# Reordered setup, a shrinking top-8 edge selection with a new completeness check, and a new engine order around each layer's start and each block step

A Trainium2 kernel in raw Bass, reviewed for correctness before it was run.

## The reference

~~~python
import numpy as np
import jax
import jax.numpy as jnp
def _softmax(x, axis=-1):
    return jax.nn.softmax(x, axis=axis)
def _gelu(x):
    return jax.nn.gelu(x, approximate=True)
def _silu(x):
    return jax.nn.silu(x)
def _sigmoid(x):
    return jax.nn.sigmoid(x)
def _layernorm(x, axis=-1, eps=1e-05):
    m = jnp.mean(x, axis=axis, keepdims=True)
    v = jnp.var(x, axis=axis, keepdims=True)
    return (x - m) / jnp.sqrt(v + eps)
def _scatter_add(tgt, idx, src, axis=0):
    return tgt.at[idx].add(src)
def _segment_sum(src, seg, n):
    return jax.ops.segment_sum(src, seg, n)
kernel_name = 'mk_gnn_resnorm_d1_gnn_r32_bd027d'
def setup_inputs(seed: int=0):
    np.random.seed(seed)
    _w = jnp.asarray
    def _rec_inputs():
        import jax
        import jax.numpy as jnp
        _gk = jax.random.key(seed)
        x = -0.000202 + 1 * jax.random.normal(jax.random.fold_in(_gk, 1), (50000, 128), jnp.float32)
        _s = jax.random.randint(jax.random.fold_in(_gk, 2), (12500,), 0, 50000, jnp.int32)
        _d = jax.random.randint(jax.random.fold_in(_gk, 3), (12500,), 0, 50000, jnp.int32)
        _loop = jnp.arange(50000, dtype=jnp.int32)
        src = jnp.concatenate([_s, _d, _loop])
        dst = jnp.concatenate([_d, _s, _loop])
        _o = jnp.argsort(dst, stable=True)
        src = src[_o]
        dst = dst[_o]
        return (x, src, dst)
    x, src, dst = _rec_inputs()
    def _L0_gnn_setup():
        import jax, jax.numpy as jnp
        import numpy as np
        NUM_LAYERS = 4
        HIDDEN = 128
        N_NODES = 50000
        N_EDGES = 25000
        def _gru_cell(inp, h, w_ih, w_hh, b_ih, b_hh):
            gi = inp @ w_ih.T + b_ih
            gh = h @ w_hh.T + b_hh
            i_r, i_z, i_n = jnp.split(gi, 3, axis=-1)
            h_r, h_z, h_n = jnp.split(gh, 3, axis=-1)
            r = jax.nn.sigmoid(i_r + h_r)
            z = jax.nn.sigmoid(i_z + h_z)
            n = jnp.tanh(i_n + r * h_n)
            return (1.0 - z) * n + z * h
        key = jax.random.key(seed)
        ks = jax.random.split(key, 8)
        s = 1.0 / np.sqrt(HIDDEN)
        node_embed = jax.random.normal(ks[0], (N_NODES, HIDDEN), dtype=jnp.float32)
        edge_index = jax.random.randint(ks[1], (2, N_EDGES), 0, N_NODES, dtype=jnp.int64)
        weight = jax.random.normal(ks[2], (NUM_LAYERS, HIDDEN, HIDDEN), dtype=jnp.float32) * s
        w_ih = jax.random.normal(ks[3], (3 * HIDDEN, HIDDEN), dtype=jnp.float32) * s
        w_hh = jax.random.normal(ks[4], (3 * HIDDEN, HIDDEN), dtype=jnp.float32) * s
        b_ih = jax.random.normal(ks[5], (3 * HIDDEN,), dtype=jnp.float32) * s
        b_hh = jax.random.normal(ks[6], (3 * HIDDEN,), dtype=jnp.float32) * s
        return {'node_embed': node_embed, 'edge_index': edge_index, 'weight': weight, 'w_ih': w_ih, 'w_hh': w_hh, 'b_ih': b_ih, 'b_hh': b_hh}
    _L0_gnn_all = _L0_gnn_setup()
    _L0_gnn_in = {k: v for k, v in _L0_gnn_all.items() if k in ('weight', 'w_ih', 'w_hh', 'b_ih', 'b_hh')}
    del _L0_gnn_all
    return {'x': x, 'src': src, 'dst': dst, 'L0_gnn_weight': _L0_gnn_in['weight'], 'L0_gnn_w_ih': _L0_gnn_in['w_ih'], 'L0_gnn_w_hh': _L0_gnn_in['w_hh'], 'L0_gnn_b_ih': _L0_gnn_in['b_ih'], 'L0_gnn_b_hh': _L0_gnn_in['b_hh']}
def reference(x, src, dst, L0_gnn_weight, L0_gnn_w_ih, L0_gnn_w_hh, L0_gnn_b_ih, L0_gnn_b_hh):
    import jax
    import jax.numpy as jnp
    def _L0_gnn_ref(node_embed, edge_index, weight, w_ih, w_hh, b_ih, b_hh):
        import jax, jax.numpy as jnp
        import numpy as np
        NUM_LAYERS = 4
        HIDDEN = 128
        N_NODES = 50000
        N_EDGES = 25000
        def _gru_cell(inp, h, w_ih, w_hh, b_ih, b_hh):
            gi = inp @ w_ih.T + b_ih
            gh = h @ w_hh.T + b_hh
            i_r, i_z, i_n = jnp.split(gi, 3, axis=-1)
            h_r, h_z, h_n = jnp.split(gh, 3, axis=-1)
            r = jax.nn.sigmoid(i_r + h_r)
            z = jax.nn.sigmoid(i_z + h_z)
            n = jnp.tanh(i_n + r * h_n)
            return (1.0 - z) * n + z * h
        src = edge_index[0]
        dst = edge_index[1]
        n_nodes = node_embed.shape[0]
        x = node_embed
        for l in range(NUM_LAYERS):
            m = x @ weight[l]
            agg = jax.ops.segment_sum(m[src], dst, num_segments=n_nodes)
            x = _gru_cell(agg, x, w_ih, w_hh, b_ih, b_hh)
        return x + node_embed
    edge_index = jnp.stack([src, dst])
    x = _layernorm(x + _L0_gnn_ref(x, edge_index, L0_gnn_weight, L0_gnn_w_ih, L0_gnn_w_hh, L0_gnn_b_ih, L0_gnn_b_hh), axis=-1)
    return x
_drawn_inputs = setup_inputs
def setup_inputs(seed=0):
    import zlib
    import numpy as np
    out = dict(_drawn_inputs(seed))
    spreads = {}
    factors = {}
    for name, (base, spread) in spreads.items():
        noise = np.random.default_rng([zlib.crc32(name.encode()), seed]).standard_normal(out[name].shape)
        drawn = base * np.exp(spread * noise) if base else spread * noise
        out[name] = jnp.asarray(drawn.astype(out[name].dtype))
    for name, factor in factors.items():
        out[name] = (out[name] * factor).astype(out[name].dtype)
    return out
~~~

## The kernel before

This version passed the check below.

Parts that the change does not touch are left out, as marked.

~~~python
from contextlib import ExitStack
import concourse.bass as bass
from concourse import mybir
F32 = mybir.dt.float32
F32R = mybir.dt.float32r
I32 = mybir.dt.int32
ALU = mybir.AluOpType
ACT = mybir.ActivationFunctionType
P = 128
D = 128
ROWS = 100
RPP = 4
BLK = ROWS * RPP
TILES = 2
CAP = TILES * P
RING = 5
CHUNK = 120
WCH = 7
WIN = CHUNK * WCH
EPS = 1e-5
NLAG = 3
V_DIAG = 2
V_ROWS = 10
V_BIAS = 11
V_WEIGHTS = V_BIAS + 1
V_SLOTS = V_WEIGHTS + 9 + 2 * (CAP // 8) - 1 + 3
V_TABLES = V_SLOTS + 1
V_CHECKS = V_TABLES + 3
V_FLAG = V_CHECKS + 1
def build(nc, x, src, dst, weight, w_ih, w_hh, b_ih, b_hh, out):
    N = x.shape[0]
    E = src.shape[0]
    L = weight.shape[0]
    NB = N // BLK
    GROUPS = NB // RING
    EP = NB
    EC = E // EP
    CPR = EC // CHUNK
    NCH = E // CHUNK
    assert NB * BLK == N and GROUPS * RING == NB and EP * EC == E and CPR * CHUNK == EC and NB <= P
    edge_sum = nc.dram_tensor("edge_sum", [N, D], F32, kind="Internal").ap()
    states = [x] + [nc.dram_tensor(f"state_{l}", [N, D], F32, kind="Internal").ap() for l in range(1, L)]
# ... lines 43 to 46 left out
    with ctx:
        def sb(name, shape, dt=F32):
            return ctx.enter_context(nc.sbuf_tensor(name, shape, dt))
        def ps(name, cols):
            return ctx.enter_context(nc.psum_tensor(name, [P, cols], F32))
        def sem(name):
            return ctx.enter_context(nc.semaphore(name))
# ... lines 54 to 138 left out
        pHN = ps("pHN", 512)
        pIN = ps("pIN", 512)
        pO = ps("pO", 1024)
        s_w = sem("weights_loaded")
        s_edges = sem("edges_loaded")
        s_const = sem("constants_made")
        s_wt = sem("weight_transposes_done")
        s_wtc = sem("weight_transposes_copied")
        s_wf = sem("fused_weights_done")
        s_wfc = sem("fused_weights_copied")
        s_v = sem("vector_setup_steps")
        s_bc = sem("row_firsts_broadcast")
        s_win = sem("windows_gathered")
        s_tab = sem("tables_transposed")
        s_load = [sem(f"rows_loaded_{u}") for u in range(RING)]
        s_xld = [sem(f"x_rows_loaded_{u}") for u in range(RING)]
        s_gath = [sem(f"edges_gathered_{u}") for u in range(RING)]
        s_store = [sem(f"rows_stored_{u}") for u in range(RING)]
        s_pH = sem("h_transposed")
        s_hT = sem("h_copied")
        s_hhi = sem("h_high_parts")
        s_hlo = sem("h_low_parts")
        s_ghi = sem("gathered_high_parts")
        s_glo = sem("gathered_low_parts")
        s_ahi = sem("agg_high_parts")
# ... lines 164 to 200 left out
        def blocks(eng, step):
# ... lines 202 to 206 left out
            for u in range(RING):
                step(GROUPS - 1, u, False, u == RING - 1)
        def after(i, u, k=1):
            i, u = i + (u + k) // RING, (u + k) % RING
            return RING * i + u, u, i
# ... lines 212 to 220 left out
        def _(sp):
            sp.dma_start(dst_i[0:EP, :], dst.rearrange("(p j) -> p j", p=EP)).then_inc(s_edges, 16)
            sp.dma_start(src_i[0:EP, :], src.rearrange("(p j) -> p j", p=EP)).then_inc(s_edges, 16)
            sp.wait_ge(s_const, 1)
# ... lines 225 to 241 left out
            def fast_path():
# ... lines 243 to 269 left out
                for u in range(RING):
                    sp.wait_ge(s_store[u], 16 * GROUPS * L)
            def general_path():
                for l in range(L):
# ... lines 274 to 278 left out
                    def edge_row(r, first):
                        if not (first and l == 0):
                            sp.wait_ge(s_esc, 16 * (l * NCH + r))
                            sp.nop(nofuse=True)
                        for arr, to in ((src, e_src), (dst, e_dst)):
# ... lines 284 to 286 left out
                    with sp.Fori(1, NCH) as r:
                        edge_row(r, False)
                    sp.wait_ge(s_esc, 16 * NCH * (l + 1))
                    def one(b, first):
                        if not (first and l == 0):
# ... lines 292 to 299 left out
                sp.wait_ge(s_store[0], 16 * NB * L)
            sp.wait_ge(s_v, V_FLAG)
            flag = sp.value_load(flag_i[0:1, 0:1])
            with sp.If(flag == 0):
# ... lines 304 to 307 left out
        def _(pool):
            nc.gpsimd.memset(nxt_i[:, :], N).then_inc(s_const, 1)
            nc.gpsimd.memset(ones[:, :], 1.0).then_inc(s_const, 1)
            nc.gpsimd.memset(ident[:, :], 0.0).then_inc(s_zero, 1)
            nc.gpsimd.iota(node_of_col[:, :], [[1, RPP], [RPP, ROWS]], base=0, channel_multiplier=0,
                           allow_small_or_imprecise_dtypes=True).then_inc(s_const, 1)
            nc.gpsimd.iota(blk_start[:, :], [[0, 1]], base=0, channel_multiplier=BLK,
                           allow_small_or_imprecise_dtypes=True).then_inc(s_const, 1)
            pool.wait_ge(s_zero, 1)
            nc.gpsimd.affine_select(out=ident[:, :], in_=ident[:, :], compare_op=ALU.not_equal, fill=1.0, base=0,
                                    pattern=[[-1, P]], channel_multiplier=1).then_inc(s_const, 1)
            nc.gpsimd.memset(win_dst[:, :], -1).then_inc(s_zero, 1)
            nc.gpsimd.memset(win_src[:, :], 0).then_inc(s_zero, 1)
            nc.gpsimd.memset(gath[:, :, :, :], 0.0).then_inc(s_zero, 1)
            nc.gpsimd.memset(mhalf[:, :], -0.5).then_inc(s_zero, 1)
            nc.gpsimd.memset(zeros[:, :], 0.0).then_inc(s_zero, 1)
            nc.gpsimd.memset(before[:, :], 1.0).then_inc(s_zero, 1)
            pool.wait_ge(s_zero, 7)
            nc.gpsimd.affine_select(out=before[:, :], in_=before[:, :], compare_op=ALU.is_gt, fill=0.0, base=0,
                                    pattern=[[-1, CHUNK]], channel_multiplier=1).then_inc(s_zero, 1)
            pool.wait_ge(s_v, V_ROWS)
            for m in range(WCH):
                for arr, win in ((dst, win_dst), (src, win_src)):
                    pool.indirect_dma_start(
                        out=win[0:NB, m * CHUNK:(m + 1) * CHUNK], out_offset=None,
                        in_=arr.rearrange("(r j) -> r j", j=CHUNK),
                        in_offset=bass.IndirectOffsetOnAxis(ap=chunk_i[0:NB, m:m + 1], axis=0),
                        bounds_check=NCH - 1, oob_is_err=False).then_inc(s_win, 16)
            last_node = pool.to_reg(N - 1)
            def split_h(l, b, u):
                pool.wait_ge(s_hhi, l * NB + b + 1)
                nc.gpsimd.tensor_tensor(h_lo[:, u, :], hT[:, u, :], h_hi[:, u, :].bitcast(F32),
                                        ALU.subtract).then_inc(s_hlo, 1)
            def root(b, u):
                pool.wait_ge(s_eps, b + 1)
                nc.gpsimd.tensor_tensor(rstd[:, u, :], veps[:, u, :], mhalf[:, :], ALU.pow).then_inc(s_rstd, 1)
            def fast_path():
                for l in range(L):
                    if l:
                        for u in range(RING):
                            pool.wait_ge(s_store[u], 16 * GROUPS * l)
                    def gather(b, u, used):
                        g = l * NB + b
                        if used:
# ... lines 352 to 355 left out
                        pool.nop(nofuse=True)
                        for j in range(TILES):
                            pool.indirect_dma_start(
                                out=gath[:, u, j, :], out_offset=None, in_=states[l],
                                in_offset=bass.IndirectOffsetOnAxis(ap=idx[:, j, u:u + 1], axis=0),
                                bounds_check=last_node, oob_is_err=False).then_inc(s_gath[u], 16)
                    def split_gathered(b, u):
                        pool.wait_ge(s_ghi, l * NB + b + 1)
                        nc.gpsimd.tensor_tensor(g_lo[:, u, :, :], gath[:, u, :, :], g_hi[:, u, :, :].bitcast(F32),
                                                ALU.subtract).then_inc(s_glo, 1)
                    def step(i, u, first, last):
                        if first:
                            for v in range(RING - 1):
                                gather(v, v, l > 0)
                            for v in range(3):
                                split_gathered(v, v)
                                if v < 2:
                                    split_h(l, v, v)
                        if exists(i, u, RING - 1):
                            nb, nu, ni = after(i, u, RING - 1)
                            gather(nb, nu, l > 0 or not isinstance(ni, int) or ni > 0)
                        if exists(i, u, 2):
                            split_h(l, *after(i, u, 2)[:2])
                        if exists(i, u, 3):
                            split_gathered(*after(i, u, 3)[:2])
                        if l == L - 1 and exists_before(i, u, NLAG):
                            root(*after(i, u, -NLAG)[:2])
                    blocks(pool, step)
# ... lines 384 to 386 left out
            def general_path():
                for l in range(L):
                    def edge_row(r, first):
# ... lines 390 to 392 left out
                        for frm, at, to in ((states[l], e_src, e_rows), (edge_sum, e_dst, e_old)):
                            pool.indirect_dma_start(out=to[:, :], out_offset=None, in_=frm,
                                                    in_offset=bass.IndirectOffsetOnAxis(ap=at[:, :], axis=0),
                                                    bounds_check=last_node, oob_is_err=False).then_inc(s_ego[l], 16)
                        pool.wait_ge(s_ev, 5 * (k + 1))
                        pool.nop(nofuse=True)
                        pool.indirect_dma_start(out=edge_sum, in_=e_new[:, :], in_offset=None,
                                                out_offset=bass.IndirectOffsetOnAxis(ap=e_at[:, :], axis=0),
                                                bounds_check=last_node, oob_is_err=False).then_inc(s_esc, 16)
                    edge_row(0, True)
                    with pool.Fori(1, NCH) as r:
                        edge_row(r, False)
                    def one(b, first):
                        split_h(l, b, 0)
                        if l == L - 1:
                            root(b, 0)
                    one_by_one(pool, one)
            pool.wait_ge(s_v, V_FLAG)
            flag = pool.value_load(flag_i[0:1, 0:1])
            with pool.If(flag == 0):
                fast_path()
            with pool.Else():
                general_path()
        @block.tensor
        def _(pe):
            pe.wait_ge(s_w, 5 * 16)
            pe.wait_ge(s_const, 5)
            for l in range(L):
                nc.tensor.transpose(pH[:, l * D:(l + 1) * D], w_in[:, l, :], ident[:, :])
            for c in range(3):
                nc.tensor.transpose(pA[:, c * D:(c + 1) * D], wih_in[:, c, :], ident[:, :])
            for c in range(3):
                last = nc.tensor.transpose(pR[:, c * D:(c + 1) * D], whh_in[:, c, :], ident[:, :])
            last.then_inc(s_wt, 1)
            pe.wait_ge(s_wtc, 3)
            for l, bank in enumerate((pZ, pHN, pIN, pH)):
                nc.tensor.matmul(bank[:, 0:3 * D], wT[:, l, :], wihT[:, :], start=True, stop=True).then_inc(s_wf, 1)
            pe.wait_ge(s_v, V_DIAG)
            for m in range(CPR):
                c = m * P
                last = nc.tensor.matmul(pO[0:NB, c:c + EP], ones[0:EP, 0:NB], diag[0:EP, m, 0:EP], start=True, stop=True)
            last.then_inc(s_bc, 1)
            pe.wait_ge(s_v, V_SLOTS)
            for j in range(TILES):
                nc.tensor.transpose(pA[:, j * NB:(j + 1) * NB], slot_dl[0:NB, j * P:(j + 1) * P], ident[0:NB, 0:NB])
            for j in range(TILES):
                last = nc.tensor.transpose(pA[:, (TILES + j) * NB:(TILES + j + 1) * NB],
                                           slot_src[0:NB, j * P:(j + 1) * P], ident[0:NB, 0:NB])
            last.then_inc(s_tab, 1)
            pe.wait_ge(s_v, V_CHECKS)
            pe.wait_ge(s_wfc, L)
            nc.tensor.matmul(pR[0:1, 0:1], checks[0:NB, :], ones[0:NB, 0:1], start=True, stop=True).then_inc(s_flag, 1)
            def at_least(s, value, start):
                if not start:
                    pe.wait_ge(s, value)
            def turn_h(l, b, u, loads, start):
                g = l * NB + b
                pe.wait_ge(s_load[u], 16 * loads)
                at_least(s_hhi, g, start)
                for k in range(RPP):
# ... lines 453 to 455 left out
            def sum_edges(l, b, u, start):
                g = l * NB + b
                pe.wait_ge(s_glo, g + 1)
                pe.wait_ge(s_sel, g + 1)
                at_least(s_agg, g, start)
                passes = [(part, j) for j in range(TILES) for part in (g_hi, g_lo)]
# ... lines 462 to 465 left out
            def gates(l, b, u, start):
                g = l * NB + b
                pe.wait_ge(s_hlo, g + 1)
                pe.wait_ge(s_alo, g + 1)
                def product(bank, c, sides):
                    passes = []
# ... lines 472 to 487 left out
            def turn_back(l, b, u, start):
                g = l * NB + b
                pe.wait_ge(s_new, g + 1)
                if l == L - 1:
                    if start:
                        pe.wait_ge(s_o, l * NB)
                    else:
                        pe.wait_ge(s_y, b)
                else:
                    at_least(s_o, g, start and l == 0)
                for k in range(RPP):
                    last = nc.tensor.transpose(pO[0:ROWS, k * D:(k + 1) * D], newT[:, u, k * ROWS:(k + 1) * ROWS],
                                               ident[:, :])
                last.then_inc(s_pO, 1)
            def fast_path():
                for l in range(L):
                    def step(i, u, first, last):
                        start = first and l == 0
                        if first:
                            turn_h(l, 0, 0, GROUPS * l + 1, start)
                            sum_edges(l, 0, 0, start)
                            turn_h(l, 1, 1, GROUPS * l + 1, False)
                        if exists(i, u, 2):
                            nb, nu, ni = after(i, u, 2)
                            turn_h(l, nb, nu, GROUPS * l + ni + 1, False)
                        if not last:
                            sum_edges(l, *after(i, u)[:2], False)
                        gates(l, RING * i + u, u, start)
                        if not first:
                            pb, pu, _ = after(i, u, -1)
                            turn_back(l, pb, pu, isinstance(i, int) and pb == 0)
                        if last:
                            turn_back(l, RING * i + u, u, False)
                    blocks(pe, step)
            def general_path():
                for l in range(L):
                    def edge_row(r, first):
                        k = l * NCH + r
                        pe.wait_ge(s_ediag, k + 1)
                        nc.tensor.matmul(pZ[0:CHUNK, 0:CHUNK], ones[0:CHUNK, 0:CHUNK], e_diag[:, :],
                                         start=True, stop=True).then_inc(s_ebc, 1)
                        pe.wait_ge(s_ev, 5 * k + 2)
                        pe.wait_ge(s_ego[l], 2 * 16 * (r + 1))
                        nc.tensor.matmul(pHN[0:CHUNK, 0:D], e_same[:, :], e_rows[:, :],
                                         start=True, stop=True).then_inc(s_esum, 1)
                    edge_row(0, True)
                    with pe.Fori(1, NCH) as r:
                        edge_row(r, False)
                    def one(b, first):
                        start = first and l == 0
                        turn_h(l, b, 0, l * NB + b + 1, start)
                        pe.wait_ge(s_agld, 16 * (l * NB + b + 1))
                        at_least(s_agg, l * NB + b, start)
                        for k in range(RPP):
# ... lines 542 to 546 left out
                    one_by_one(pe, one)
            pe.wait_ge(s_v, V_FLAG)
            flag = pe.value_load(flag_i[0:1, 0:1])
            with pe.If(flag == 0):
# ... lines 551 to 554 left out
        def _(act):
# ... lines 556 to 559 left out
            for l, bank in enumerate((pZ, pHN, pIN, pH)):
                act.wait_ge(s_wf, l + 1)
                nc.scalar.copy(wf_hi[:, l, :], bank[:, 0:3 * D]).then_inc(s_wfc, 1)
            def copy_h(l, b, u):
                act.wait_ge(s_pH, l * NB + b + 1)
                nc.scalar.copy(hT[:, u, :], pH[:, 0:BLK]).then_inc(s_hT, 1)
                nc.scalar.copy(h_hi[:, u, :], pH[:, 0:BLK]).then_inc(s_hhi, 1)
            def high_gathered(l, b, u, gathers):
                act.wait_ge(s_gath[u], 16 * TILES * gathers)
                nc.scalar.copy(g_hi[:, u, :, :].rearrange("p j d -> p (j d)"),
                               gath[:, u, :, :].rearrange("p j d -> p (j d)")).then_inc(s_ghi, 1)
            def high_part(l, b, u):
                act.wait_ge(s_agg, l * NB + b + 1)
                nc.scalar.copy(a_hi[:, u, :], aggT[:, u, :]).then_inc(s_ahi, 1)
            def r_gate(l, b, u):
                act.wait_ge(s_R, l * NB + b + 1)
                nc.scalar.activation(rg[:, :], pR[:, 0:BLK], ACT.Sigmoid, bias=bsum[:, 0:1]).then_inc(s_r, 1)
            def n_and_z(l, b, u):
                g = l * NB + b
                act.wait_ge(s_t2, g + 1)
                nc.scalar.activation(ng[:, :], t2[:, :], ACT.Tanh, bias=bih[:, 2:3]).then_inc(s_n, 1)
                act.wait_ge(s_Z, g + 1)
                nc.scalar.activation(zg[:, :], pZ[:, 0:BLK], ACT.Sigmoid, bias=bsum[:, 1:2]).then_inc(s_z, 1)
            def rows_out(l, b, u, stored):
                g = l * NB + b
                if stored is not None:
                    act.wait_ge(s_store[u], 16 * stored)
                if l < L - 1:
                    act.wait_ge(s_pO, g + 1)
                    nc.scalar.copy(o_rows[:, u, :], pO[0:ROWS, 0:RPP * D]).then_inc(s_o, 1)
                else:
                    act.wait_ge(s_nmr, b + 1)
                    for k in range(RPP):
                        last = nc.scalar.activation(o_rows[:, u, k * D:(k + 1) * D], y_rows[:, u, k * D:(k + 1) * D],
                                                    ACT.Identity, bias=nmr[:, u, k:k + 1], scale=rstd[:, u, k:k + 1])
                    last.then_inc(s_o, 1)
            def fast_path():
                for l in range(L):
                    lag = NLAG + 1 if l == L - 1 else 1
                    def earlier(i):
                        return None if l == 0 and isinstance(i, int) and i == 0 else GROUPS * l + i
                    def step(i, u, first, last):
                        if first:
                            copy_h(l, 0, 0)
                            high_gathered(l, 0, 0, GROUPS * l + 1)
                            high_part(l, 0, 0)
                            copy_h(l, 1, 1)
                            high_gathered(l, 1, 1, GROUPS * l + 1)
                            high_gathered(l, 2, 2, GROUPS * l + 1)
                        if exists(i, u, 2):
                            copy_h(l, *after(i, u, 2)[:2])
                        if exists(i, u, 3):
                            nb, nu, ni = after(i, u, 3)
                            high_gathered(l, nb, nu, GROUPS * l + ni + 1)
                        r_gate(l, RING * i + u, u)
                        if not last:
                            high_part(l, *after(i, u)[:2])
                        n_and_z(l, RING * i + u, u)
                        if exists_before(i, u, lag):
                            pb, pu, pi = after(i, u, -lag)
                            rows_out(l, pb, pu, earlier(pi))
                    blocks(act, step)
                    for k in range(lag, 0, -1):
                        pb, pu, pi = after(GROUPS, 0, -k)
                        rows_out(l, pb, pu, earlier(pi))
            def general_path():
                for l in range(L):
                    def one(b, first):
                        copy_h(l, b, 0)
# ... lines 629 to 632 left out
                    one_by_one(act, one)
            act.wait_ge(s_v, V_FLAG)
            flag = act.value_load(flag_i[0:1, 0:1])
            with act.If(flag == 0):
# ... lines 637 to 640 left out
        def _(dve):
            steps = [0]
            def done(ins):
                steps[0] += 1
                ins.then_inc(s_v, 1)
                dve.wait_ge(s_v, steps[0])
            v = nc.vector
            n_ = slice(0, NB)
            dve.wait_ge(s_edges, 4 * 16)
            dve.wait_ge(s_const, 5)
            firsts = dst_i[0:EP, :].rearrange("p (m j) -> p m j", j=CHUNK)[:, :, 0]
            done(v.tensor_copy(stat[0:EP, 0:CPR], firsts))
# ... lines 653 to 661 left out
                                 accum_out=sums[0:EP, 1:2]))
            done(v.tensor_scalar(tmp_c[0:EP, 0:EC], tmp_a[0:EP, 0:EC], 1.0, None, ALU.is_equal, ALU.add,
                                 accum_out=sums[0:EP, 2:3]))
            dve.wait_ge(s_bc, 1)
            bc = pO[n_, 0:CPR * P].rearrange("p (m q) -> p m q", q=P)[:, :, 0:EP]
            done(v.tensor_scalar(tmp_c[n_, 0:CPR * EP].rearrange("p (m q) -> p m q", q=EP), bc, blk_start[n_, :], None,
                                 ALU.is_lt, ALU.add, accum_out=stat[n_, 5:6]))
            done(v.tensor_scalar(stat[n_, 6:7], stat[n_, 5:6], -1.0, 0.0, ALU.add, ALU.max))
            for m in range(WCH):
                last = v.tensor_scalar(chunk_i[n_, m:m + 1], stat[n_, 6:7], float(m), None, ALU.add)
            done(last)
            assert steps[0] == V_ROWS
            dve.wait_ge(s_w, 5 * 16)
            done(v.tensor_tensor(bsum[:, :], bih[:, :], bhh[:, :], ALU.add))
            assert steps[0] == V_BIAS
            dve.wait_ge(s_wtc, 3)
            v.tensor_tensor(whh_lo[:, :], pR[:, 0:3 * D], whh_hi[:, :].bitcast(F32), ALU.subtract)
            dve.wait_ge(s_wfc, L)
            for l, bank in enumerate((pZ, pHN, pIN, pH)):
                last = v.tensor_tensor(wf_lo[:, l, :], bank[:, 0:3 * D], wf_hi[:, l, :].bitcast(F32), ALU.subtract)
            done(last)
            assert steps[0] == V_WEIGHTS
            dve.wait_ge(s_win, 2 * WCH * 16)
            done(v.tensor_copy(winf[n_, :], win_dst[n_, :]))
            done(v.tensor_tensor(tmp_b[n_, :], winf[n_, 0:WIN], winf[n_, 1:WIN + 1], ALU.is_equal))
            done(v.tensor_scalar(tmp_a[n_, :], winf[n_, 0:WIN], blk_start[n_, :], None, ALU.subtract))
            done(v.scalar_tensor_tensor(tmp_c[n_, :], tmp_a[n_, :], 0.0, tmp_b[n_, :], ALU.is_ge, ALU.mult))
            done(v.scalar_tensor_tensor(tmp_b[n_, :], tmp_a[n_, :], float(BLK), tmp_c[n_, :], ALU.is_lt, ALU.mult,
                                        accum_out=sums[n_, 3:4]))
            done(v.tensor_scalar(dl_i[n_, :], tmp_a[n_, :], 0.0, float(BLK - 1), ALU.max, ALU.min))
            done(v.tensor_scalar(key_i[n_, :], dl_i[n_, :], 16, 1 << 30, ALU.logical_shift_left, ALU.bitwise_or))
            done(v.tensor_tensor(dl_i[n_, :], key_i[n_, :], win_src[n_, :], ALU.bitwise_or))
            done(v.tensor_tensor(tmp_a[n_, :], dl_i[n_, :].bitcast(F32), tmp_b[n_, :], ALU.mult))
            cur, nxt = tmp_a, tmp_c
            for r in range(CAP // 8):
                done(v.max(keys[n_, 8 * r:8 * r + 8], cur[n_, :]))
                if r < CAP // 8 - 1:
                    done(v.match_replace(nxt[n_, :], keys[n_, 8 * r:8 * r + 8], cur[n_, :], 0.0))
                    cur, nxt = nxt, cur
            ki = keys[n_, :].bitcast(I32)
            v.tensor_scalar(slot_dl_i[n_, :], ki, 16, None, ALU.logical_shift_right)
            v.tensor_scalar(slot_ok_i[n_, :], ki, 30, None, ALU.logical_shift_right)
            done(v.tensor_scalar(slot_src_i[n_, :], ki, 0xFFFF, None, ALU.bitwise_and))
            v.tensor_scalar(slot_dl[n_, :], slot_dl_i[n_, :], -16384.0, None, ALU.add)
            done(v.tensor_scalar(tmp_b[n_, 0:CAP], slot_ok_i[n_, :], -65536.0, 65536.0, ALU.mult, ALU.add))
            done(v.tensor_tensor(slot_src[n_, :], tmp_b[n_, 0:CAP], slot_src_i[n_, :], ALU.add))
            assert steps[0] == V_SLOTS
            dve.wait_ge(s_tab, 1)
            v.tensor_copy(edge_dl[:, :, :].rearrange("p j b -> p (j b)"), pA[:, 0:TILES * NB])
            done(v.tensor_copy(edge_src[:, :, :].rearrange("p j b -> p (j b)"), pA[:, TILES * NB:2 * TILES * NB]))
            assert steps[0] == V_TABLES
            done(v.tensor_tensor(checks[n_, :], sums[n_, 0:1], sums[n_, 1:2], ALU.subtract))
            done(v.scalar_tensor_tensor(checks[n_, :], checks[n_, :], float(EC), sums[n_, 2:3], ALU.add, ALU.subtract))
            done(v.scalar_tensor_tensor(checks[n_, :], sums[n_, 3:4], float(CAP), checks[n_, :], ALU.is_gt, ALU.add))
            assert steps[0] == V_CHECKS
            dve.wait_ge(s_flag, 1)
            done(v.tensor_tensor(flag_i[0:1, 0:1], pR[0:1, 0:1], dst_i[0:1, 0:1], ALU.add))
            assert steps[0] == V_FLAG
            def select(b, u, j):
                ins = v.tensor_scalar(sel[:, u, j, :], node_of_col[:, :], edge_dl[:, j, bass.ds(b, 1)], None, ALU.is_equal)
                if j == TILES - 1:
                    ins.then_inc(s_sel, 1)
            def low_part(l, b, u):
                dve.wait_ge(s_ahi, l * NB + b + 1)
                v.tensor_tensor(a_lo[:, u, :], aggT[:, u, :], a_hi[:, u, :].bitcast(F32), ALU.subtract).then_inc(s_alo, 1)
            def aggregate(l, b, u):
                g = l * NB + b
                dve.wait_ge(s_hT, g + 1)
                dve.wait_ge(s_pA, g + 1)
                v.tensor_tensor(aggT[:, u, :], pA[:, 0:BLK], hT[:, u, :], ALU.add).then_inc(s_agg, 1)
            def n_argument(l, b, u, start, between=lambda: None):
                g = l * NB + b
                if not start:
# ... lines 735 to 737 left out
                v.scalar_tensor_tensor(t1[:, :], pHN[:, 0:BLK], bhh[:, 2:3], rg[:, :],
                                       ALU.add, ALU.mult).then_inc(s_t1, 1)
                between()
                dve.wait_ge(s_IN, g + 1)
                dve.wait_ge(s_t1, g + 1)
                v.tensor_tensor(t2[:, :], pIN[:, 0:BLK], t1[:, :], ALU.add).then_inc(s_t2, 1)
            def mix(l, b, u, fill_d=lambda: None, fill_e=lambda: None):
                g = l * NB + b
                dve.wait_ge(s_n, g + 1)
                v.tensor_tensor(t1[:, :], hT[:, u, :], ng[:, :], ALU.subtract).then_inc(s_d, 1)
                fill_d()
                dve.wait_ge(s_z, g + 1)
                dve.wait_ge(s_d, g + 1)
                v.tensor_tensor(t2[:, :], zg[:, :], t1[:, :], ALU.mult).then_inc(s_e, 1)
                fill_e()
                dve.wait_ge(s_e, g + 1)
                v.tensor_tensor(newT[:, u, :], t2[:, :], ng[:, :], ALU.add).then_inc(s_new, 1)
            def residual(l, b, u, loads):
                dve.wait_ge(s_pO, l * NB + b + 1)
                dve.wait_ge(s_xld[u], 16 * loads)
                v.scalar_tensor_tensor(y_rows[:, u, :], x_rows[:, u, :], 2.0, pO[0:ROWS, 0:RPP * D],
                                       ALU.mult, ALU.add).then_inc(s_y, 1)
            def row_stats(b, u):
                dve.wait_ge(s_y, b + 1)
# ... lines 762 to 764 left out
            def moments(b, u):
                dve.wait_ge(s_bn, b + 1)
                v.tensor_tensor(mv[:, u, :, 0], bn[:, u, :, 1], bn[:, u, :, 4], ALU.add)
                v.scalar_tensor_tensor(mv[:, u, :, 1], bn[:, u, :, 2], D * EPS, bn[:, u, :, 5], ALU.add, ALU.add)
                v.tensor_tensor(mv[:, u, :, 2], bn[:, u, :, 1], bn[:, u, :, 4], ALU.subtract).then_inc(s_mv, 1)
            def squared_difference(b, u):
                dve.wait_ge(s_mv, 2 * b + 1)
                v.scalar_tensor_tensor(mv[:, u, :, 3], mv[:, u, :, 2], 0.25, mv[:, u, :, 2],
                                       ALU.mult, ALU.mult).then_inc(s_mv, 1)
            def variance(b, u):
                dve.wait_ge(s_mv, 2 * b + 2)
                v.scalar_tensor_tensor(veps[:, u, :], mv[:, u, :, 1], 1.0 / D, mv[:, u, :, 3],
                                       ALU.mult, ALU.add).then_inc(s_eps, 1)
            def shift(b, u):
                dve.wait_ge(s_rstd, b + 1)
                v.scalar_tensor_tensor(nmr[:, u, :], mv[:, u, :, 0], -0.5, rstd[:, u, :],
                                       ALU.mult, ALU.mult).then_inc(s_nmr, 1)
            def fast_path():
                for l in range(L):
                    def step(i, u, first, last):
                        if first:
                            for j in range(TILES):
                                select(0, 0, j)
                            aggregate(l, 0, 0)
                            for v_ in (1, 2):
                                for j in range(TILES):
                                    select(v_, v_, j)
                            low_part(l, 0, 0)
                        def select_later(j):
                            if exists(i, u, 3):
                                select(*after(i, u, 3)[:2], j)
                        def on_rows(work):
                            if l == L - 1 and exists_before(i, u, NLAG):
                                work(*after(i, u, -NLAG)[:2])
                        rows_too = l == L - 1 and exists_before(i, u, NLAG - 1)
                        if rows_too:
                            pb, pu, pi = after(i, u, 1 - NLAG)
                            residual(l, pb, pu, pi + 1)
                        on_rows(moments)
# ... lines 804 to 835 left out
            def general_path():
                dve.wait_ge(s_zero, 8)
                for l in range(L):
                    def edge_row(r, first):
# ... lines 840 to 843 left out
                        v.tensor_scalar(e_diag[:, :], ident[0:CHUNK, 0:CHUNK], e_dstf[:, :], None,
                                        ALU.mult).then_inc(s_ediag, 1)
                        dve.wait_ge(s_ebc, k + 1)
                        v.tensor_scalar(e_same[:, :], pZ[0:CHUNK, 0:CHUNK], e_dstf[:, :], None,
                                        ALU.is_equal).then_inc(s_ev, 1)
                        dve.wait_ge(s_ev, 5 * k + 2)
                        v.scalar_tensor_tensor(e_junk[:, :], e_same[:, :], 1.0, before[:, :], ALU.mult, ALU.mult,
                                               accum_out=e_dup[:, :]).then_inc(s_ev, 1)
                        dve.wait_ge(s_ev, 5 * k + 3)
                        v.scalar_tensor_tensor(e_at[:, :], e_dup[:, :], 65536.0, e_dstf[:, :],
                                               ALU.mult, ALU.add).then_inc(s_ev, 1)
                        dve.wait_ge(s_esum, k + 1)
                        v.tensor_tensor(e_new[:, :], pHN[0:CHUNK, 0:D], e_old[:, :], ALU.add).then_inc(s_ev, 1)
                    edge_row(0, True)
                    with dve.Fori(1, NCH) as r:
# ... lines 859 to 875 left out
_INS = ['x', 'src', 'dst', 'L0_gnn_weight', 'L0_gnn_w_ih', 'L0_gnn_w_hh', 'L0_gnn_b_ih', 'L0_gnn_b_hh']
_OUTS = [((50000, 128), 'float32')]
def kernel(**inputs):
# ... lines 879 to 884 left out
    for name in _INS:
        a = _np.ascontiguousarray(inputs[name])
        arrays[f"in_{name}_dram"] = a
        args.append(nc.dram_tensor(f"in_{name}_dram", a.shape, _mybir.dt.from_np(a.dtype), kind="ExternalInput").ap())
    for i, (shape, dtype) in enumerate(_OUTS):
        dt = _mybir.dt.from_np(_np.dtype(dtype))
        args.append(nc.dram_tensor(f"out_{i}_dram", shape, dt, kind="ExternalOutput").ap())
# ... lines 892 to 896 left out
~~~

## The change

The change shortens setup by finding each block's edge windows before the weight work, and by giving the dst windows their own semaphore so that masking starts while the src windows are still arriving. The top-8 rounds scan only the 776 columns that can hold a block's edges and drop 16 more each round. A count of the keys found is compared with the count of live edges, so any edge missed sends the run to the general path. In the fast path, the first gathers, transposes and selects are reordered, and ScalarE takes the r gate before preparing later blocks.

~~~diff
--- before.py
+++ after.py
@@ -16,15 +16,17 @@
 RING = 5
 CHUNK = 120
 WCH = 7
 WIN = CHUNK * WCH
+LIVE = CHUNK + BLK + CAP
+SHRINK = 16
 EPS = 1e-5
 NLAG = 3
 V_DIAG = 2
 V_ROWS = 10
-V_BIAS = 11
+V_BIAS = V_ROWS + 8
 V_WEIGHTS = V_BIAS + 1
-V_SLOTS = V_WEIGHTS + 9 + 2 * (CAP // 8) - 1 + 3
+V_SLOTS = V_WEIGHTS + 2 + 2 * (CAP // 8) - 1 + 4
 V_TABLES = V_SLOTS + 1
 V_CHECKS = V_TABLES + 3
 V_FLAG = V_CHECKS + 1
 def build(nc, x, src, dst, weight, w_ih, w_hh, b_ih, b_hh, out):
@@ -147,9 +149,10 @@
         s_wf = sem("fused_weights_done")
         s_wfc = sem("fused_weights_copied")
         s_v = sem("vector_setup_steps")
         s_bc = sem("row_firsts_broadcast")
-        s_win = sem("windows_gathered")
+        s_win = sem("dst_windows_gathered")
+        s_winsrc = sem("src_windows_gathered")
         s_tab = sem("tables_transposed")
         s_load = [sem(f"rows_loaded_{u}") for u in range(RING)]
         s_xld = [sem(f"x_rows_loaded_{u}") for u in range(RING)]
         s_gath = [sem(f"edges_gathered_{u}") for u in range(RING)]
@@ -325,15 +328,15 @@
             pool.wait_ge(s_zero, 7)
             nc.gpsimd.affine_select(out=before[:, :], in_=before[:, :], compare_op=ALU.is_gt, fill=0.0, base=0,
                                     pattern=[[-1, CHUNK]], channel_multiplier=1).then_inc(s_zero, 1)
             pool.wait_ge(s_v, V_ROWS)
-            for m in range(WCH):
-                for arr, win in ((dst, win_dst), (src, win_src)):
+            for arr, win, arrived in ((dst, win_dst, s_win), (src, win_src, s_winsrc)):
+                for m in range(WCH):
                     pool.indirect_dma_start(
                         out=win[0:NB, m * CHUNK:(m + 1) * CHUNK], out_offset=None,
                         in_=arr.rearrange("(r j) -> r j", j=CHUNK),
                         in_offset=bass.IndirectOffsetOnAxis(ap=chunk_i[0:NB, m:m + 1], axis=0),
-                        bounds_check=NCH - 1, oob_is_err=False).then_inc(s_win, 16)
+                        bounds_check=NCH - 1, oob_is_err=False).then_inc(arrived, 16)
             last_node = pool.to_reg(N - 1)
             def split_h(l, b, u):
                 pool.wait_ge(s_hhi, l * NB + b + 1)
                 nc.gpsimd.tensor_tensor(h_lo[:, u, :], hT[:, u, :], h_hi[:, u, :].bitcast(F32),
@@ -364,11 +367,11 @@
                         nc.gpsimd.tensor_tensor(g_lo[:, u, :, :], gath[:, u, :, :], g_hi[:, u, :, :].bitcast(F32),
                                                 ALU.subtract).then_inc(s_glo, 1)
                     def step(i, u, first, last):
                         if first:
-                            for v in range(RING - 1):
-                                gather(v, v, l > 0)
+                            gather(0, 0, l > 0)
                             for v in range(3):
+                                gather(v + 1, v + 1, l > 0)
                                 split_gathered(v, v)
                                 if v < 2:
                                     split_h(l, v, v)
                         if exists(i, u, RING - 1):
@@ -414,10 +417,15 @@
             with pool.Else():
                 general_path()
         @block.tensor
         def _(pe):
+            pe.wait_ge(s_const, 5)
+            pe.wait_ge(s_v, V_DIAG)
+            for m in range(CPR):
+                c = m * P
+                last = nc.tensor.matmul(pO[0:NB, c:c + EP], ones[0:EP, 0:NB], diag[0:EP, m, 0:EP], start=True, stop=True)
+            last.then_inc(s_bc, 1)
             pe.wait_ge(s_w, 5 * 16)
-            pe.wait_ge(s_const, 5)
             for l in range(L):
                 nc.tensor.transpose(pH[:, l * D:(l + 1) * D], w_in[:, l, :], ident[:, :])
             for c in range(3):
                 nc.tensor.transpose(pA[:, c * D:(c + 1) * D], wih_in[:, c, :], ident[:, :])
@@ -426,13 +434,8 @@
             last.then_inc(s_wt, 1)
             pe.wait_ge(s_wtc, 3)
             for l, bank in enumerate((pZ, pHN, pIN, pH)):
                 nc.tensor.matmul(bank[:, 0:3 * D], wT[:, l, :], wihT[:, :], start=True, stop=True).then_inc(s_wf, 1)
-            pe.wait_ge(s_v, V_DIAG)
-            for m in range(CPR):
-                c = m * P
-                last = nc.tensor.matmul(pO[0:NB, c:c + EP], ones[0:EP, 0:NB], diag[0:EP, m, 0:EP], start=True, stop=True)
-            last.then_inc(s_bc, 1)
             pe.wait_ge(s_v, V_SLOTS)
             for j in range(TILES):
                 nc.tensor.transpose(pA[:, j * NB:(j + 1) * NB], slot_dl[0:NB, j * P:(j + 1) * P], ident[0:NB, 0:NB])
             for j in range(TILES):
@@ -504,10 +507,10 @@
                     def step(i, u, first, last):
                         start = first and l == 0
                         if first:
                             turn_h(l, 0, 0, GROUPS * l + 1, start)
+                            turn_h(l, 1, 1, GROUPS * l + 1, False)
                             sum_edges(l, 0, 0, start)
-                            turn_h(l, 1, 1, GROUPS * l + 1, False)
                         if exists(i, u, 2):
                             nb, nu, ni = after(i, u, 2)
                             turn_h(l, nb, nu, GROUPS * l + ni + 1, False)
                         if not last:
@@ -600,21 +603,21 @@
                         return None if l == 0 and isinstance(i, int) and i == 0 else GROUPS * l + i
                     def step(i, u, first, last):
                         if first:
                             copy_h(l, 0, 0)
+                            copy_h(l, 1, 1)
                             high_gathered(l, 0, 0, GROUPS * l + 1)
                             high_part(l, 0, 0)
-                            copy_h(l, 1, 1)
                             high_gathered(l, 1, 1, GROUPS * l + 1)
                             high_gathered(l, 2, 2, GROUPS * l + 1)
+                        r_gate(l, RING * i + u, u)
                         if exists(i, u, 2):
                             copy_h(l, *after(i, u, 2)[:2])
+                        if not last:
+                            high_part(l, *after(i, u)[:2])
                         if exists(i, u, 3):
                             nb, nu, ni = after(i, u, 3)
                             high_gathered(l, nb, nu, GROUPS * l + ni + 1)
-                        r_gate(l, RING * i + u, u)
-                        if not last:
-                            high_part(l, *after(i, u)[:2])
                         n_and_z(l, RING * i + u, u)
                         if exists_before(i, u, lag):
                             pb, pu, pi = after(i, u, -lag)
                             rows_out(l, pb, pu, earlier(pi))
@@ -670,8 +673,17 @@
             for m in range(WCH):
                 last = v.tensor_scalar(chunk_i[n_, m:m + 1], stat[n_, 6:7], float(m), None, ALU.add)
             done(last)
             assert steps[0] == V_ROWS
+            dve.wait_ge(s_win, WCH * 16)
+            done(v.tensor_copy(winf[n_, :], win_dst[n_, :]))
+            done(v.tensor_tensor(tmp_b[n_, :], winf[n_, 0:WIN], winf[n_, 1:WIN + 1], ALU.is_equal))
+            done(v.tensor_scalar(tmp_a[n_, :], winf[n_, 0:WIN], blk_start[n_, :], None, ALU.subtract))
+            done(v.scalar_tensor_tensor(tmp_c[n_, :], tmp_a[n_, :], 0.0, tmp_b[n_, :], ALU.is_ge, ALU.mult))
+            done(v.scalar_tensor_tensor(tmp_b[n_, :], tmp_a[n_, :], float(BLK), tmp_c[n_, :], ALU.is_lt, ALU.mult,
+                                        accum_out=sums[n_, 3:4]))
+            done(v.tensor_scalar(dl_i[n_, :], tmp_a[n_, :], 0.0, float(BLK - 1), ALU.max, ALU.min))
+            done(v.tensor_scalar(key_i[n_, :], dl_i[n_, :], 16, 1 << 30, ALU.logical_shift_left, ALU.bitwise_or))
             dve.wait_ge(s_w, 5 * 16)
             done(v.tensor_tensor(bsum[:, :], bih[:, :], bhh[:, :], ALU.add))
             assert steps[0] == V_BIAS
             dve.wait_ge(s_wtc, 3)
@@ -680,25 +692,20 @@
             for l, bank in enumerate((pZ, pHN, pIN, pH)):
                 last = v.tensor_tensor(wf_lo[:, l, :], bank[:, 0:3 * D], wf_hi[:, l, :].bitcast(F32), ALU.subtract)
             done(last)
             assert steps[0] == V_WEIGHTS
-            dve.wait_ge(s_win, 2 * WCH * 16)
-            done(v.tensor_copy(winf[n_, :], win_dst[n_, :]))
-            done(v.tensor_tensor(tmp_b[n_, :], winf[n_, 0:WIN], winf[n_, 1:WIN + 1], ALU.is_equal))
-            done(v.tensor_scalar(tmp_a[n_, :], winf[n_, 0:WIN], blk_start[n_, :], None, ALU.subtract))
-            done(v.scalar_tensor_tensor(tmp_c[n_, :], tmp_a[n_, :], 0.0, tmp_b[n_, :], ALU.is_ge, ALU.mult))
-            done(v.scalar_tensor_tensor(tmp_b[n_, :], tmp_a[n_, :], float(BLK), tmp_c[n_, :], ALU.is_lt, ALU.mult,
-                                        accum_out=sums[n_, 3:4]))
-            done(v.tensor_scalar(dl_i[n_, :], tmp_a[n_, :], 0.0, float(BLK - 1), ALU.max, ALU.min))
-            done(v.tensor_scalar(key_i[n_, :], dl_i[n_, :], 16, 1 << 30, ALU.logical_shift_left, ALU.bitwise_or))
+            dve.wait_ge(s_winsrc, WCH * 16)
             done(v.tensor_tensor(dl_i[n_, :], key_i[n_, :], win_src[n_, :], ALU.bitwise_or))
             done(v.tensor_tensor(tmp_a[n_, :], dl_i[n_, :].bitcast(F32), tmp_b[n_, :], ALU.mult))
             cur, nxt = tmp_a, tmp_c
+            width = LIVE
             for r in range(CAP // 8):
-                done(v.max(keys[n_, 8 * r:8 * r + 8], cur[n_, :]))
+                done(v.max(keys[n_, 8 * r:8 * r + 8], cur[n_, 0:width]))
                 if r < CAP // 8 - 1:
-                    done(v.match_replace(nxt[n_, :], keys[n_, 8 * r:8 * r + 8], cur[n_, :], 0.0))
+                    width -= SHRINK
+                    done(v.match_replace(nxt[n_, 0:width], keys[n_, 8 * r:8 * r + 8], cur[n_, 0:width], 0.0))
                     cur, nxt = nxt, cur
+            done(v.tensor_scalar(tmp_b[n_, 0:CAP], keys[n_, :], 0.0, None, ALU.is_gt, ALU.add, accum_out=sums[n_, 4:5]))
             ki = keys[n_, :].bitcast(I32)
             v.tensor_scalar(slot_dl_i[n_, :], ki, 16, None, ALU.logical_shift_right)
             v.tensor_scalar(slot_ok_i[n_, :], ki, 30, None, ALU.logical_shift_right)
             done(v.tensor_scalar(slot_src_i[n_, :], ki, 0xFFFF, None, ALU.bitwise_and))
@@ -711,9 +718,10 @@
             done(v.tensor_copy(edge_src[:, :, :].rearrange("p j b -> p (j b)"), pA[:, TILES * NB:2 * TILES * NB]))
             assert steps[0] == V_TABLES
             done(v.tensor_tensor(checks[n_, :], sums[n_, 0:1], sums[n_, 1:2], ALU.subtract))
             done(v.scalar_tensor_tensor(checks[n_, :], checks[n_, :], float(EC), sums[n_, 2:3], ALU.add, ALU.subtract))
-            done(v.scalar_tensor_tensor(checks[n_, :], sums[n_, 3:4], float(CAP), checks[n_, :], ALU.is_gt, ALU.add))
+            done(v.scalar_tensor_tensor(checks[n_, :], sums[n_, 3:4], sums[n_, 4:5], checks[n_, :],
+                                        ALU.not_equal, ALU.add))
             assert steps[0] == V_CHECKS
             dve.wait_ge(s_flag, 1)
             done(v.tensor_tensor(flag_i[0:1, 0:1], pR[0:1, 0:1], dst_i[0:1, 0:1], ALU.add))
             assert steps[0] == V_FLAG
@@ -782,14 +790,12 @@
             def fast_path():
                 for l in range(L):
                     def step(i, u, first, last):
                         if first:
-                            for j in range(TILES):
-                                select(0, 0, j)
+                            for early in range(3):
+                                for j in range(TILES):
+                                    select(early, early, j)
                             aggregate(l, 0, 0)
-                            for v_ in (1, 2):
-                                for j in range(TILES):
-                                    select(v_, v_, j)
                             low_part(l, 0, 0)
                         def select_later(j):
                             if exists(i, u, 3):
                                 select(*after(i, u, 3)[:2], j)
~~~

## The check

The check is the build for the chip, then a run in the instruction-level simulator with its race detector on. The run must end, and the outputs must be finite and agree with the reference within bounds. The ways it can end:

A. it passes
B. a data race: two accesses to the same memory (SBUF, PSUM or DRAM) that nothing orders, a PSUM bank conflict among them
C. a semaphore race: a wait that different increments can meet, or an increment or clear that is not ordered with a wait and can change what the wait sees
D. deadlock or hang: instructions wait on each other for ever, whether the build finds the cycle, the simulator stops, or the run times out
E. NaN or inf turns up in an output or on the way
F. wrong values: finite, but they differ from the reference by more than the check allows
G. a read of memory that was never written or still holds another tile's data, or an access out of bounds
H. the build refuses the kernel: no space, an operand or instruction that the hardware rules do not allow, or a check of the builder such as low-precision accumulation
I. the chip stops the program with an error

## The review, before the run

Sizes: N=50000, E=75000, NB=125, NCH=625, WIN=840, LIVE=120+400+256=776.

**Vector step counts.** After `V_ROWS` come seven window steps and `bsum`, which is +8. `V_WEIGHTS` is +1. The slots part has 2 + 32 `max` + 31 `match_replace` + 4, which matches `2 + 2 * (CAP // 8) - 1 + 4`. The tables and checks steps are still +1 and +3. Every assert holds, and the PE waits name the constants.

**Window semaphores.** Seven dst gathers raise `s_win` to 112 and seven src gathers raise `s_winsrc` to 112. Vector waits for `WCH * 16` on each. `win_src` is first read at the OR, after `dve.wait_ge(s_winsrc, WCH * 16)`. The -1 and 0 fills precede the DMAs through `pool.wait_ge(s_zero, 7)`.

**Setup cycle.** PE now does the `pO` broadcast first. It needs `s_const` 5 and `V_DIAG`, neither of which depends on PE. `V_ROWS` needs `s_bc`, Pool needs `V_ROWS`, and Vector then needs the windows and later `s_wtc`, which PE and ScalarE reach alone. `pR` and the four fused-weight banks are not rewritten until after `V_CHECKS` or `V_FLAG`, so the later `whh_lo` and `wf_lo` reads are safe.

**Shrinking selection.** Keys rise along the window, so each round takes edges from the right. Round r reads `cur[0:776-16r]`, exactly what the previous `match_replace` wrote; the last width is 280. With offset 120 and 238 edges, losing one at round r needs fewer than 8r-18 self-loops among the top 8r edges. About 13r are expected, so random data do not come near this. A lost edge makes `sums[3]` differ from `sums[4]` and selects the general path, so it cannot give silent wrong values. A key lying only in the dropped columns needs no replacement.

**Buffers in selection.** `tmp_b` is overwritten only after the mask multiply. Each dependent step is closed by `done`. The pointer scalar in the `not_equal` check is a legal [P,1] operand.

**Fast path, ScalarE order.** Step b is now `r_gate(b)`, `copy_h(b+2)`, `high_part(b+1)`, `high_gathered(b+3)`, `n_and_z(b)`.
- `r_gate(b)` needs gates(b). In front of it PE has `turn_h(b+2)`, which needs `copy_h(b+1)` from step b-1, and `sum_edges(b+1)`, which needs `split_gathered(b+1)` from Pool step b-2. No cycle.
- `rg` is free because `n_and_z(b-1)` waited on `s_t2`.
- The `hT`, `h_hi` and `g_hi` slots are written later than before, so their reuse is no weaker.

**Layer start.** Pool still issues gathers 0 to 3, and `split_gathered(0)` needs only gather 0. PE's `turn_h(1)` waits for `copy_h(0)` through `s_hhi`, and ScalarE's `copy_h(1)` precedes anything waiting on `sum_edges(0)`. `gather(3)` waits behind `split_h(1)`, already fed. Early selects overwrite slots 0 to 2, whose previous readers (blocks 120 to 122) Vector has already aggregated through `s_pA`.

**Least trusted.**
1. In the last layer, `shift(b-3)` waits for Pool's `root(b-3)`. That sits behind `split_gathered(b+3)`, hence `high_gathered(b+3)`, which now follows `high_part(b+1)` and so needs `aggregate(b+1)`. If the unseen Vector step put `shift` before `aggregate`, this would deadlock. `aggregate(b+1)` must already precede the `s_n` wait in `mix(b)`, because `high_part(b+1)` came before `n_and_z(b)` in the old order too. `shift` ends a chain of moments, squared difference, variance and a Pool power, so a late place is far more likely.
2. `sums[n_, 4:5]` needs a fifth column. The old code shows columns 0 to 3 used, and the unchanged declaration is not shown.

Numerics of the gates and the norm are untouched.

Chances: A 83%, B 3%, C 1%, D 5%, E 0.5%, F 2%, G 1.5%, H 3.5%, I 0.5%.

Forecast: A

## The result

The version passed the check.

## Which parts matter

Each of these was run through the same check:

- the change without its part at lines 368 to 434 (from `for v in range(RING - 1):`) of the kernel before: passed the check
- the change without its part at lines 614 to 692 (from `r_gate(l, RING * i + u, u)`) of the kernel before: was refused by the build ("AssertionError:  /   line 900, in kernel: build(nc, *args) /   line 646, in build: @block.vector")

## Why

The evidence that decides is the pass itself: the build, the race detector and the comparison were all clean.

**Shrinking scan.** `tmp_b` marks an edge whose successor has the same dst, so it drops the last edge of each node. In the reference's data that is the self-loop.
- A block whose marked edges fit in CAP spans at most 400 + 256 edges. It starts at most 120 columns into the window, so `LIVE = CHUNK + BLK + CAP` (776) covers it.
- Each round reads what the round before wrote. `match_replace(nxt[n_, 0:width], ...)` writes the reduced width and the next `max` reads `cur[n_, 0:width]`. Lowering `width` after the `match_replace` instead would keep the read inside the written part. Letting `max` read more than was written could bring back keys from two rounds earlier, taken since (not run).
- With offset 120 and 238 marked edges, and setting aside the order inside one node, nothing is lost if, for each s, at least 8s − 18 self-loops lie among the edges that the first s rounds have passed. About 13s are expected.

**Completeness check.** `sums[n_, 3:4]` counts marked edges over all 840 columns, and `sums[n_, 4:5]` counts positive keys found. `ALU.not_equal` adds one to the block's check on any shortfall, and a nonzero flag sends the run to the general path. It also covers the old `is_gt` test against CAP, because 256 slots cannot equal a larger count. Keeping the old test beside the shrink would have let a skipped edge through as a wrong sum (not run).

**Window semaphores.** Seven dst gathers raise `s_win` to 112 and seven src gathers raise `s_winsrc` to 112. `win_src` is read only after `dve.wait_ge(s_winsrc, WCH * 16)`. One shared semaphore with a wait for 112 could have been met partly by src gathers. The Trainium skill, "DMA: Bandwidth & Descriptors", describes in-flight transfers filling each other's count that way.

**Step counts.** `V_BIAS = V_ROWS + 8` is seven window steps plus `bsum`. The run without lines 614 to 692 was refused with an AssertionError under `@block.vector`. By count, the first assert to fail there is the one on `V_BIAS`, with 11 steps against 18. The message does not name the assert. That run therefore says nothing about the ScalarE order.

**Layer start.** The new order on ScalarE needs the new order on PE.
- On ScalarE, `copy_h(l, 1, 1)` now comes before `high_gathered(l, 0, 0, ...)`. On PE, `turn_h` of block 1 now comes before `sum_edges` of block 0.
- Suppose only ScalarE had moved. PE would hold at `sum_edges(0)` for `s_glo`, ahead of `turn_h(1)`. ScalarE would hold at `copy_h(1)` for `turn_h(1)`, ahead of `high_gathered(0)`. Pool's `split_gathered(0)`, which raises `s_glo`, needs `high_gathered(0)`. That is a cycle (not run).

**Block steps.** `high_gathered(b+3)` now follows `high_part(b+1)`. The latter needs `aggregate(b+1)`, then `sum_edges(b+1)`, then `split_gathered(b+1)`, which Pool issued two steps earlier. In the printed lines the chain leads backwards; the place of `aggregate` in Vector's step is not printed.

**Pool's gathers and PE's setup order.** The run without lines 368 to 434 also passed, so these reorderings are not needed for a correct result beside the rest of the change.

**Not settled.** No output says which branch the flag chose. The marked edges average 25000/125 = 200 a block with a spread near 14, which points to the fast path. The general path was therefore probably not exercised. The ScalarE, PE-step and Vector orders of the fast path were not tested apart.

## On a chip

The pass does not show that the narrower scans and new orders save time on a chip; no timing was shown. The order in which the gathers land on a chip may differ from the simulator's. For the windows, the split semaphores with full-count waits are what covers this, resting on the code and on the Trainium skill's account of DMA completion counts.

## The review in hindsight

The forecast was right. The step that decided the riskiest part was "A lost edge makes `sums[3]` differ from `sums[4]` and selects the general path". It turns the data-dependent shrink into a question of speed rather than of values. Tracing the engine order by block number found no cycle in the printed lines, and the step count matched the asserts.

Two steps were looser than they read. "Keys rise along the window" holds only for the node part of the key: the low 16 bits carry src, and the stable sort does not order src inside one node. The count check, not strict order, is what makes the scan safe. The review also gave 776 without deriving that a fitting block must end inside it; offset at most 120, 400 last edges and at most CAP marked ones give the bound.

The two doubts it ranked least trusted, the place of `shift` and the fifth column of `sums`, produced no failure in this run.

## What to carry to other kernels

When a change narrows a scan on an assumption about the data, look for a count taken over the full range and compared with what was found, with a safe branch on a mismatch. When a batch of DMAs is split so that one half can be used early, give each half its own semaphore and wait for its full count. When two engines' orders change together, trace the new orders against each other, and also each engine's new order against the other's old one, since one half alone may close a cycle. Recount step constants whenever steps move: the build here refused a version whose count no longer matched.
